# Cross-attention softmax evacuation shared between two engines, tree folds, and the second layernorm's normalisation moved to the scalar engine

A Trainium2 kernel in raw Bass, reviewed for correctness before it was run.

## The reference

~~~python
import numpy as np
import jax
import jax.numpy as jnp
def _softmax(x, axis=-1):
    return jax.nn.softmax(x, axis=axis)
def _gelu(x):
    return jax.nn.gelu(x, approximate=True)
def _silu(x):
    return jax.nn.silu(x)
def _sigmoid(x):
    return jax.nn.sigmoid(x)
def _layernorm(x, axis=-1, eps=1e-05):
    m = jnp.mean(x, axis=axis, keepdims=True)
    v = jnp.var(x, axis=axis, keepdims=True)
    return (x - m) / jnp.sqrt(v + eps)
def _scatter_add(tgt, idx, src, axis=0):
    return tgt.at[idx].add(src)
def _segment_sum(src, seg, n):
    return jax.ops.segment_sum(src, seg, n)
kernel_name = 'mk_decoder_postln_d1_seqx_r8_9e42a9'
def setup_inputs(seed: int=0):
    np.random.seed(seed)
    _w = jnp.asarray
    def _rec_inputs():
        import jax
        import jax.numpy as jnp
        _rk = jax.random.key(seed)
        x = -0.0009532 + 1.001 * jax.random.normal(jax.random.fold_in(_rk, 1), (8, 128, 512), jnp.float32)
        _lenS = 128 - jax.random.randint(jax.random.fold_in(_rk, 7), (8,), 0, max(1, 128 // 4) + 1, jnp.int32)
        _lenS2 = 128 - jax.random.randint(jax.random.fold_in(_rk, 8), (8,), 0, max(1, 128 // 4) + 1, jnp.int32)
        _ctx_4096P = jax.random.normal(jax.random.fold_in(_rk, 11), (8, 16, 512), jnp.float32)
        _ctx_4096c = jax.random.dirichlet(jax.random.fold_in(_rk, 511), 0.3 * jnp.ones((16,), jnp.float32), (8, 128))
        _ctx_4096t = jnp.einsum('bsk,bkd->bsd', _ctx_4096c, _ctx_4096P)
        _ctx_4096t = _ctx_4096t * jax.lax.rsqrt(jnp.mean(jnp.square(_ctx_4096t)) + 1e-12) * 0.953939
        ctx_4096 = -0.000394068 + 0.999852 * (_ctx_4096t + 0.3 * jax.random.normal(jax.random.fold_in(_rk, 611), (8, 128, 512), jnp.float32))
        return (x, ctx_4096)
    x, ctx_4096 = _rec_inputs()
    def _L0_attn_setup():
        import jax, jax.numpy as jnp
        import numpy as np
        import math
        B, S, H = (1, 256, 512)
        NH, NKV, HD = (32, 8, 128)
        GS = 128
        WBITS = 4
        ZERO = float(2 ** (WBITS - 1))
        THETA = 10000.0
        def _dequant_matmul(x, qw, scales):
            w = (qw.astype(jnp.float32) - ZERO) * jnp.repeat(scales, GS, axis=0)
            return x @ w
        def _rope_tables(seq_len, dtype):
            inv_freq = 1.0 / THETA ** (jnp.arange(0, HD, 2, dtype=jnp.float32) / HD)
            freqs = jnp.arange(seq_len, dtype=jnp.float32)[:, None] * inv_freq
            emb = jnp.concatenate([freqs, freqs], axis=-1)
            return (jnp.cos(emb).astype(dtype), jnp.sin(emb).astype(dtype))
        def _rotate_half(x):
            x1, x2 = jnp.split(x, 2, axis=-1)
            return jnp.concatenate([-x2, x1], axis=-1)
        def _apply_rope(x, cos, sin):
            return x * cos[None, None] + _rotate_half(x) * sin[None, None]
        key = jax.random.key(seed)
        ks = jax.random.split(key, 9)
        small = lambda k, shp: jax.random.uniform(k, shp, jnp.float32) * 0.01 + 0.001
        return {'hidden_states': jax.random.normal(ks[0], (B, S, H), jnp.float32), 'scales_q': small(ks[1], (H // GS, NH * HD)), 'scales_k': small(ks[2], (H // GS, NKV * HD)), 'scales_v': small(ks[3], (H // GS, NKV * HD)), 'scales_o': small(ks[4], (NH * HD // GS, H)), 'qw_q': jax.random.randint(ks[5], (H, NH * HD), 0, 2 ** WBITS, jnp.int32), 'qw_k': jax.random.randint(ks[6], (H, NKV * HD), 0, 2 ** WBITS, jnp.int32), 'qw_v': jax.random.randint(ks[7], (H, NKV * HD), 0, 2 ** WBITS, jnp.int32), 'qw_o': jax.random.randint(ks[8], (NH * HD, H), 0, 2 ** WBITS, jnp.int32)}
    _L0_attn_all = _L0_attn_setup()
    _L0_attn_in = {k: v for k, v in _L0_attn_all.items() if k in ('scales_q', 'scales_k', 'scales_v', 'scales_o', 'qw_q', 'qw_k', 'qw_v', 'qw_o')}
    del _L0_attn_all
    def _L0_xattn_setup():
        import jax, jax.numpy as jnp
        import numpy as np
        B, S, D = (2, 197, 512)
        HEADS = 16
        key = jax.random.key(seed)
        ks = jax.random.split(key, 9)
        inp = {'q': jax.random.normal(ks[0], (B, S, D), dtype=jnp.float32), 'v': jax.random.normal(ks[1], (B, S, D), dtype=jnp.float32), 'k': jax.random.normal(ks[2], (B, S, D), dtype=jnp.float32), 'Wq': jax.random.normal(ks[3], (D, D), dtype=jnp.float32) * 0.02, 'bq': jax.random.normal(ks[4], (D,), dtype=jnp.float32) * 0.02, 'Wk': jax.random.normal(ks[5], (D, D), dtype=jnp.float32) * 0.02, 'bk': jax.random.normal(ks[6], (D,), dtype=jnp.float32) * 0.02, 'Wv': jax.random.normal(ks[7], (D, D), dtype=jnp.float32) * 0.02, 'bv': jax.random.normal(ks[8], (D,), dtype=jnp.float32) * 0.02, 'head_num': HEADS}
        return inp
    _L0_xattn_all = _L0_xattn_setup()
    _L0_xattn_in = {k: v for k, v in _L0_xattn_all.items() if k in ('Wq', 'bq', 'Wk', 'bk', 'Wv', 'bv')}
    del _L0_xattn_all
    def _L0_ffn_setup():
        import jax, jax.numpy as jnp
        import numpy as np
        B, S, IN, OUT = (4, 256, 512, 512)
        E, K, R = (8, 2, 16)
        CAP_FACTOR = 3.0
        ALPHA = 1.0 / R
        LN_EPS = 1e-05
        key = jax.random.key(seed)
        ks = jax.random.split(key, 6)
        return {'x': jax.random.normal(ks[0], (B, S, IN), dtype=jnp.float32), 'weight': jax.random.normal(ks[1], (OUT, IN), dtype=jnp.float32) * 0.02, 'lora_A': jax.random.normal(ks[2], (E, IN, R), dtype=jnp.float32) / np.sqrt(R), 'lora_B': jax.random.normal(ks[3], (E, R, OUT), dtype=jnp.float32) * 0.02, 'gw1': jax.random.normal(ks[4], (4 * E, IN), dtype=jnp.float32) * 0.02, 'gb1': jnp.zeros((4 * E,), dtype=jnp.float32), 'ln_gamma': jnp.ones((4 * E,), dtype=jnp.float32), 'ln_beta': jnp.zeros((4 * E,), dtype=jnp.float32), 'gw2': jax.random.normal(ks[5], (E, 4 * E), dtype=jnp.float32) * 0.02, 'gb2': jnp.zeros((E,), dtype=jnp.float32)}
    _L0_ffn_all = _L0_ffn_setup()
    _L0_ffn_in = {k: v for k, v in _L0_ffn_all.items() if k in ('weight', 'lora_A', 'lora_B', 'gw1', 'gb1', 'ln_gamma', 'ln_beta', 'gw2', 'gb2')}
    del _L0_ffn_all
    return {'x': x, 'ctx_4096': ctx_4096, 'L0_attn_scales_q': _L0_attn_in['scales_q'], 'L0_attn_scales_k': _L0_attn_in['scales_k'], 'L0_attn_scales_v': _L0_attn_in['scales_v'], 'L0_attn_scales_o': _L0_attn_in['scales_o'], 'L0_attn_qw_q': _L0_attn_in['qw_q'], 'L0_attn_qw_k': _L0_attn_in['qw_k'], 'L0_attn_qw_v': _L0_attn_in['qw_v'], 'L0_attn_qw_o': _L0_attn_in['qw_o'], 'L0_xattn_Wq': _L0_xattn_in['Wq'], 'L0_xattn_bq': _L0_xattn_in['bq'], 'L0_xattn_Wk': _L0_xattn_in['Wk'], 'L0_xattn_bk': _L0_xattn_in['bk'], 'L0_xattn_Wv': _L0_xattn_in['Wv'], 'L0_xattn_bv': _L0_xattn_in['bv'], 'L0_ffn_weight': _L0_ffn_in['weight'], 'L0_ffn_lora_A': _L0_ffn_in['lora_A'], 'L0_ffn_lora_B': _L0_ffn_in['lora_B'], 'L0_ffn_gw1': _L0_ffn_in['gw1'], 'L0_ffn_gb1': _L0_ffn_in['gb1'], 'L0_ffn_ln_gamma': _L0_ffn_in['ln_gamma'], 'L0_ffn_ln_beta': _L0_ffn_in['ln_beta'], 'L0_ffn_gw2': _L0_ffn_in['gw2'], 'L0_ffn_gb2': _L0_ffn_in['gb2']}
def reference(x, ctx_4096, L0_attn_scales_q, L0_attn_scales_k, L0_attn_scales_v, L0_attn_scales_o, L0_attn_qw_q, L0_attn_qw_k, L0_attn_qw_v, L0_attn_qw_o, L0_xattn_Wq, L0_xattn_bq, L0_xattn_Wk, L0_xattn_bk, L0_xattn_Wv, L0_xattn_bv, L0_ffn_weight, L0_ffn_lora_A, L0_ffn_lora_B, L0_ffn_gw1, L0_ffn_gb1, L0_ffn_ln_gamma, L0_ffn_ln_beta, L0_ffn_gw2, L0_ffn_gb2):
    import jax
    import jax.numpy as jnp
    def _L0_attn_ref(hidden_states, scales_q, scales_k, scales_v, scales_o, qw_q, qw_k, qw_v, qw_o):
        import jax, jax.numpy as jnp
        import numpy as np
        import math
        B, S, H = (1, 256, 512)
        NH, NKV, HD = (32, 8, 128)
        GS = 128
        WBITS = 4
        ZERO = float(2 ** (WBITS - 1))
        THETA = 10000.0
        def _dequant_matmul(x, qw, scales):
            w = (qw.astype(jnp.float32) - ZERO) * jnp.repeat(scales, GS, axis=0)
            return x @ w
        def _rope_tables(seq_len, dtype):
            inv_freq = 1.0 / THETA ** (jnp.arange(0, HD, 2, dtype=jnp.float32) / HD)
            freqs = jnp.arange(seq_len, dtype=jnp.float32)[:, None] * inv_freq
            emb = jnp.concatenate([freqs, freqs], axis=-1)
            return (jnp.cos(emb).astype(dtype), jnp.sin(emb).astype(dtype))
        def _rotate_half(x):
            x1, x2 = jnp.split(x, 2, axis=-1)
            return jnp.concatenate([-x2, x1], axis=-1)
        def _apply_rope(x, cos, sin):
            return x * cos[None, None] + _rotate_half(x) * sin[None, None]
        b, s, _ = hidden_states.shape
        q = _dequant_matmul(hidden_states, qw_q, scales_q).reshape(b, s, NH, HD).transpose(0, 2, 1, 3)
        k = _dequant_matmul(hidden_states, qw_k, scales_k).reshape(b, s, NKV, HD).transpose(0, 2, 1, 3)
        v = _dequant_matmul(hidden_states, qw_v, scales_v).reshape(b, s, NKV, HD).transpose(0, 2, 1, 3)
        cos, sin = _rope_tables(s, hidden_states.dtype)
        q = _apply_rope(q, cos, sin)
        k = _apply_rope(k, cos, sin)
        rep = NH // NKV
        k = jnp.repeat(k, rep, axis=1)
        v = jnp.repeat(v, rep, axis=1)
        scores = jnp.einsum('bhqd,bhkd->bhqk', q, k) / math.sqrt(HD)
        causal = jnp.tril(jnp.ones((s, s), dtype=bool))
        scores = jnp.where(causal[None, None], scores, jnp.finfo(scores.dtype).min)
        attn = jax.nn.softmax(scores.astype(jnp.float32), axis=-1).astype(q.dtype)
        ctx = jnp.einsum('bhqk,bhkd->bhqd', attn, v)
        ctx = ctx.transpose(0, 2, 1, 3).reshape(b, s, NH * HD)
        return _dequant_matmul(ctx, qw_o, scales_o)
    def _L0_xattn_ref(q, v, k, Wq, bq, Wk, bk, Wv, bv, head_num):
        import jax, jax.numpy as jnp
        import numpy as np
        B, S, D = (2, 197, 512)
        HEADS = 16
        b, s, _ = q.shape
        hide = Wq.shape[0]
        hd = hide // head_num
        def proj(x, W, bias):
            y = x @ W.T + bias
            return y.reshape(b, s, head_num, hd).transpose(0, 2, 1, 3).reshape(b * head_num, s, hd)
        Q = proj(q, Wq, bq)
        K = proj(k, Wk, bk)
        V = proj(v, Wv, bv)
        scores = jnp.einsum('bqd,bkd->bqk', Q, K) / jnp.sqrt(jnp.asarray(hd, jnp.float32))
        attn = jax.nn.softmax(scores, axis=0)
        res = jnp.einsum('bqk,bkd->bqd', attn, V)
        out = res.reshape(b, head_num, s, hd).transpose(0, 2, 3, 1).reshape(b, s, hd * head_num)
        return out
    def _L0_ffn_ref(x, weight, lora_A, lora_B, gw1, gb1, ln_gamma, ln_beta, gw2, gb2):
        import jax, jax.numpy as jnp
        import numpy as np
        B, S, IN, OUT = (4, 256, 512, 512)
        E, K, R = (8, 2, 16)
        CAP_FACTOR = 3.0
        ALPHA = 1.0 / R
        LN_EPS = 1e-05
        orig_shape = x.shape
        xf = x.reshape(-1, orig_shape[-1])
        N = xf.shape[0]
        capacity = int(CAP_FACTOR * N / E)
        h = xf @ gw1.T + gb1
        mu = jnp.mean(h, axis=-1, keepdims=True)
        var = jnp.mean((h - mu) ** 2, axis=-1, keepdims=True)
        h = (h - mu) * jax.lax.rsqrt(var + LN_EPS) * ln_gamma + ln_beta
        h = jax.nn.relu(h)
        gates = h @ gw2.T + gb2
        top_v, top_i = jax.lax.top_k(gates, K)
        top_g = jax.nn.softmax(top_v, axis=-1)
        onehot = (top_i[..., None] == jnp.arange(E)).astype(xf.dtype)
        counts = onehot.sum(axis=0)
        allowed = (counts <= capacity).astype(xf.dtype)
        w = jnp.einsum('nke,nk,ke->ne', onehot, top_g, allowed)
        main = xf @ weight.T
        tmp = jnp.einsum('ni,eir->enr', xf, lora_A)
        tmp = tmp * w.T[:, :, None]
        lora = jnp.einsum('enr,ero->no', tmp, lora_B) * ALPHA
        out = main + lora
        return out.reshape(*orig_shape[:-1], weight.shape[0])
    x = _layernorm(x + _L0_attn_ref(x, L0_attn_scales_q, L0_attn_scales_k, L0_attn_scales_v, L0_attn_scales_o, L0_attn_qw_q, L0_attn_qw_k, L0_attn_qw_v, L0_attn_qw_o), axis=-1)
    x = _layernorm(x + _L0_xattn_ref(x, ctx_4096, ctx_4096, L0_xattn_Wq, L0_xattn_bq, L0_xattn_Wk, L0_xattn_bk, L0_xattn_Wv, L0_xattn_bv, 16), axis=-1)
    x = _layernorm(x + _L0_ffn_ref(x, L0_ffn_weight, L0_ffn_lora_A, L0_ffn_lora_B, L0_ffn_gw1, L0_ffn_gb1, L0_ffn_ln_gamma, L0_ffn_ln_beta, L0_ffn_gw2, L0_ffn_gb2), axis=-1)
    return x
_drawn_inputs = setup_inputs
def setup_inputs(seed=0):
    import zlib
    import numpy as np
    out = dict(_drawn_inputs(seed))
    spreads = {'L0_ffn_gb1': (0.0, 0.8),
     'L0_ffn_ln_gamma': (1.0, 0.6),
     'L0_ffn_ln_beta': (0.0, 0.8),
     'L0_ffn_gb2': (0.0, 0.472)}
    factors = {'L0_xattn_bq': 8.0,
     'L0_xattn_bk': 8.0,
     'L0_xattn_bv': 3.137,
     'L0_ffn_lora_A': 4.85,
     'L0_ffn_lora_B': 4.846,
     'L0_ffn_gw1': 5.479,
     'L0_ffn_gw2': 5.433}
    for name, (base, spread) in spreads.items():
        noise = np.random.default_rng([zlib.crc32(name.encode()), seed]).standard_normal(out[name].shape)
        drawn = base * np.exp(spread * noise) if base else spread * noise
        out[name] = jnp.asarray(drawn.astype(out[name].dtype))
    for name, factor in factors.items():
        out[name] = (out[name] * factor).astype(out[name].dtype)
    return out
~~~

## The kernel before

This version passed the check below.

Parts that the change does not touch are left out, as marked.

~~~python
from contextlib import ExitStack
import numpy as np
import concourse.bass as bass
from concourse import mybir
F32 = mybir.dt.float32
F32R = mybir.dt.float32r
BF16 = mybir.dt.bfloat16
I32 = mybir.dt.int32
U32 = mybir.dt.uint32
ALU = mybir.AluOpType
ACT = mybir.ActivationFunctionType
AX = mybir.AxisListType
P = 128
NB = 8
T = NB * P
D = 512
KC = D // P
NKV = 8
QPK = 4
NT = 2 + QPK
HALF = T // 2
LOW = P // 2
SC = 2 * (P + LOW)
BPH = NB // 2
ZERO = 8.0
SCALE = 1.0 / float(np.sqrt(P))
NEG = -3.0e38
XH = 16
XD = D // XH
XSCALE = 1.0 / float(np.sqrt(XD))
E = 8
R = 16
ER = E * R
GH = 4 * E
CAPACITY = float(int(3.0 * T / E))
ALPHA = 1.0 / R
EPS = 1e-5
LN_GROUPS = [[(0, 2), (2, 2), (4, 2), (6, 2)], [(0, 2), (2, 2), (4, 2), (6, 2)], [(0, 2), (2, 2), (4, 2), (6, 1), (7, 1)]]
UNITS = 24
UNIT_ORDER = list(range(UNITS))
SHARED = [0, 1, 4, 5]
SLOT = [4, 5, 6, 7, 0, 1, 2, 3]
APART = 5
ROPE_TILES = [0, 2, 3, 4, 5]
POOL_WEIGHTS = [0, 1, 2]
ACT_WEIGHTS = [3, 4, 5]
ARENA = 32768
HEADS_AT = 20480
OUTS = QPK * KC
RING = 3
LAST = 2 * NKV - 1
PRODUCTS = (
    "G0 G1 G2 G3 G4 G5 G6 G7 G8 O0 G9 O1 G10 G11 G12 G13 O2 O3 G14 G15 G16 O4 O5 G17 O6 G18 G19 O7 G20 O8 G21 "
    "O9 G22 G23 O10 O11 O12 O13 O14 O15").split()
FIRST_TILES = [0, 2, 3, 4, 5, 1]
FIRST_SUMS = "0.1 0.2 2.1 0.3 2.2 3.1 2.3 3.2 4.1 3.3 4.2 5.1 4.3 5.2 1.1 5.3 1.2 1.3".split()
TURNS = "V T0 T1 W0 T2 T3 W1".split()
def wait(eng, sem, value):
    if isinstance(value, int) and value <= 0:
        return
    eng.wait_ge(sem, value)
def build(nc, t, out):
    with ExitStack() as ctx:
        def sb(name, shape, dt=F32):
            return ctx.enter_context(nc.sbuf_tensor(name, shape, dt))
        def sem(name):
            return ctx.enter_context(nc.semaphore(name))
        with ExitStack() as first:
            x_hi = first.enter_context(nc.sbuf_tensor("x_hi", [P, KC, T], F32R))
            x_lo = first.enter_context(nc.sbuf_tensor("x_lo", [P, KC, T], F32R))
        late = sb("late", [P, 2 * KC * T])
        with ExitStack() as first:
            w_sb = first.enter_context(nc.sbuf_tensor("w_sb", [P, NT, KC, P], F32R))
# ... lines 74 to 84 left out
        with ExitStack() as first:
            first.enter_context(nc.sbuf_tensor("before_heads", [P, HEADS_AT], F32))
            heads_hi = first.enter_context(nc.sbuf_tensor("heads_hi", [P, 2, QPK, HALF], F32R))
            heads_lo = first.enter_context(nc.sbuf_tensor("heads_lo", [P, 2, QPK, HALF], F32R))
# ... lines 89 to 206 left out
        w_b = carve(D)
        params = sb("params", [P, 3 * GH + E + E])
        gb1_b = params[:, 0:GH]
        gamma_b = params[:, GH:2 * GH]
        beta_b = params[:, 2 * GH:3 * GH]
        gb2_b = params[:, 3 * GH:3 * GH + E]
        numbers = params[:, 3 * GH + E:3 * GH + 2 * E]
        gw2_t = sb("gw2_t", [GH, E])
        bias_qk = sb("bias_qk", [P, 2 * KC])
        ones = sb("ones", [P, P])
        minus_half = sb("minus_half", [P, NB])
        stats = sb("stats", [P, NB, 6])
        mean_var = sb("mean_var", [P, NB, 2])
        var_eps = sb("var_eps", [P, NB])
        rstd = sb("rstd", [P, NB])
        ps = ctx.enter_context(nc.psum_tensor("ps", [P, 8, 512], F32))
        banks = [ps[:, i, :] for i in range(8)]
        product_ps = [banks[0], banks[1], banks[2], banks[7]]
        first_ps = [0, 1, 2, 7, 3, 4]
        score_ps = banks[3:5]
        turn_ps = banks[5]
        pv_ps = [banks[6], banks[5]]
        def heads_of(n):
            return pv_ps[n % 2].rearrange("p (l h q) -> p h l q", l=2, q=LOW)
        consts_in = sem("consts_in")
        x_in = [[sem(f"x_{half}_{g}_in") for g in range(KC)] for half in range(2)]
        w_first_in = [sem(f"w_first_{c}_in") for c in range(NT)]
        y_in = sem("y_in")
        scales_in = sem("scales_in")
        w_in = sem("w_in")
        out_scales_in = sem("out_scales_in")
# ... lines 238 to 272 left out
        part_added = sem("part_added")
        y_turned = sem("y_turned")
        y_ready = sem("y_ready")
        stored = sem("stored")
        k2_in = sem("k2_in")
        q2_in = sem("q2_in")
        ctx_in = sem("ctx_in")
        v2_in = sem("v2_in")
        params_in = sem("params_in")
        experts_in = sem("experts_in")
        ones_ready = sem("ones_ready")
        stats_done = sem("stats_done")
        tile_stats = sem("tile_stats")
        eps_added = sem("eps_added")
        rstd_ready = sem("rstd_ready")
        normed = sem("normed")
        x_turned = sem("x_turned")
        x_t_ready = sem("x_t_ready")
        proj2_done = sem("proj2_done")
        proj2_copied = sem("proj2_copied")
        scored2 = sem("scored2")
        scores2_copied = sem("scores2_copied")
        scores2_copied_too = sem("scores2_copied_too")
        shifted2 = sem("shifted2")
        apart2_ready = sem("apart2_ready")
        factor2_ready = sem("factor2_ready")
        soft_step = sem("soft_step")
        bias_seeded = sem("bias_seeded")
        exp2_done = sem("exp2_done")
        weights2_ready = sem("weights2_ready")
        pv2_done = sem("pv2_done")
# ... lines 304 to 326 left out
        GROUPS = NT * KC
        RT = len(ROPE_TILES)
        DVE_TILES = KC - 1
        def wait_weights(eng, j, c):
            if j == 0:
                wait(eng, w_ready, place(0, c) + 1)
            elif c in ACT_WEIGHTS:
                wait(eng, act_w_ready, len(ACT_WEIGHTS) * (j - 1) + ACT_WEIGHTS.index(c) + 1)
            else:
                wait(eng, w_ready, NT + len(POOL_WEIGHTS) * (j - 1) + POOL_WEIGHTS.index(c) + 1)
        def wait_all_weights(eng, j):
            wait(eng, w_ready, NT + len(POOL_WEIGHTS) * j)
            wait(eng, act_w_ready, len(ACT_WEIGHTS) * j)
        def out_by_act(u):
            return u % KC == KC - 1
        def dve_index(u):
            return DVE_TILES * (u // KC) + u % KC
        def wait_out_read(eng, p, u):
            if out_by_act(u):
                wait(eng, out_scaled, KC * p + u // KC + 1)
            else:
                wait(eng, out_added, DVE_TILES * QPK * p + dve_index(u) + 1)
        def scaled_count(p, c, g):
            if p == 0:
# ... lines 351 to 364 left out
        def raw_of(p, c):
            return raw_first[:, c, :] if p == 0 else raw[:, c % RING, :]
        def wait_group_read(eng, p, u):
            if u % KC == 0:
                wait(eng, act_scaled, NT * p + place(p, u // KC) + 1)
            else:
                wait(eng, dve_scaled, scaled_count(p, u // KC, u % KC))
        def out_bank(p, u):
            if p == LAST - 1:
# ... lines 374 to 416 left out
            return banks[6 if b % 2 == 0 else 4]
        def x_cut_bank(g):
            return banks[6 if g % 2 == 0 else 5]
        def turn_y_bank(b):
            return banks[(1, 2, 7)[b % 3]] if b < BPH else banks[5 + b % 2]
        def turn2_bank(layer, b):
            if layer == 1:
                return banks[5]
            return banks[3 + b % 2] if b < BPH else banks[5 + b % 2]
        def proj2_bank(i):
            if i < KC:
                return banks[0]
            if i < 2 * KC:
                return banks[(3, 4, 0, 1)[i - KC]]
            return banks[i % 3]
        def wait_scores2_copied(eng, count):
            wait(eng, scores2_copied, count)
            wait(eng, scores2_copied_too, len([b for b in range(count) if b in SHARED]))
        def scores2_banks(b):
            return ps[:, 4 * (b % 2):4 * (b % 2) + 4, :]
        def rope_index(p, c):
            return RT * (p - 1) + ROPE_TILES.index(c)
        def wait_ring(eng, p, c):
            if p == 0:
                return
            if c == RING + 1:
                wait(eng, v_turned, p + 1)
            elif c >= RING:
                wait(eng, cos_done, rope_index(p, c - RING) + 1)
                wait(eng, sin_done, rope_index(p, c - RING) + 1)
            elif p > 1:
                wait(eng, cos_done, rope_index(p - 1, c + RING) + 1)
                wait(eng, sin_done, rope_index(p - 1, c + RING) + 1)
        @block.sync
        def _(sp):
# ... lines 452 to 503 left out
            W_PIECES = [(0, 1), (2,), (3,), (4,), (5,)]
# ... lines 505 to 539 left out
        def _(pool):
# ... lines 541 to 569 left out
            def phase(f):
# ... lines 571 to 581 left out
                def weights(c):
                    if load and f // 2 + 1 < NKV:
                        wait(pool, w_in, 16 * NT * (f // 2 + 1))
                        wait(pool, group_done, GROUPS * (f + 1) + KC * (c + 1))
                        convert(f // 2 + 1, c)
                def outs(*products):
# ... lines 588 to 610 left out
                outs(11, 15)
            pool.wait_ge(consts_in, 16)
            def first_cos(c):
                i = ROPE_TILES.index(c)
                wait(pool, dve_scaled, summed_count(0, c))
                nc.gpsimd.tensor_tensor(by_pair(cos_first[:, i, :]), by_pair(raw_first[:, c, :]),
                                        every_pair(cos_of(c)), ALU.mult).then_inc(first_cos_done[i], 1)
            def first_sin(c):
                i = ROPE_TILES.index(c)
                wait(pool, first_turned_in[i], 32)
                nc.gpsimd.tensor_tensor(by_pair(turned_first[:, i, :]), by_pair(turned_first[:, i, :]),
                                        every_pair(sin_of(c)), ALU.mult).then_inc(first_sin_done[i], 1)
            def first_total(c):
                i = ROPE_TILES.index(c)
                wait(pool, first_cos_done[i], 1)
                wait(pool, first_sin_done[i], 1)
                dst = by_block(k_t[:, 0:HALF]) if c == 0 else q_out(c - 2, 0)
                nc.gpsimd.tensor_tensor(dst, by_block(cos_first[:, i, :]), by_block(turned_first[:, i, :]),
                                        ALU.add).then_inc(rotated, 1)
            first_cos(0)
            first_cos(2)
# ... lines 632 to 637 left out
            phase(0)
            pool.wait_ge(y_in, 16 * BPH)
            for f in range(1, LAST):
                phase(f)
            for u in (3, 7, 11, 15):
                add_part(LAST - 1, u)
            nc.gpsimd.memset(minus_half[:, :], -0.5).then_inc(ones_ready, 1)
            nc.gpsimd.memset(ones[:, :], 1.0).then_inc(ones_ready, 1)
            pool.wait_ge(ones_ready, 2)
            groups = 0
            def inverse_deviation(layer, first, count):
                nonlocal groups
                groups += 1
                pool.wait_ge(tile_stats, layer * NB + first + count)
                nc.gpsimd.tensor_scalar(var_eps[:, first:first + count], mean_var[:, first:first + count, 1], EPS, 1.0,
                                        ALU.add, ALU.mult).then_inc(eps_added, 1)
                pool.wait_ge(eps_added, groups)
                nc.gpsimd.tensor_tensor(rstd[:, first:first + count], var_eps[:, first:first + count],
                                        minus_half[:, 0:count], ALU.pow).then_inc(rstd_ready, 1)
            inverse_deviation(0, 0, 2)
            inverse_deviation(0, 2, 2)
            for u in (3, 7, 11, 15):
                add_part(LAST, u)
            inverse_deviation(0, 4, 2)
            inverse_deviation(0, 6, 2)
            for first, count in LN_GROUPS[1]:
                inverse_deviation(1, first, count)
            pool.wait_ge(gate_var, 1)
            nc.gpsimd.tensor_tensor(g_rstd, g_var, minus_half[:, :], ALU.pow).then_inc(gate_rstd, 1)
            for first, count in LN_GROUPS[2]:
                inverse_deviation(2, first, count)
        @block.scalar
        def _(act):
            def cut_x(half, g):
                act.wait_ge(x_in[half][g], 16)
                nc.scalar.activation(x_hi[:, g, half * HALF:(half + 1) * HALF],
                                     x_stage[:, half, g, :], ACT.Copy).then_inc(x_hi_ready, 1)
            def first_weights(c):
                act.wait_ge(w_first_in[c], 16)
                nc.scalar.activation(w_sb[:, c], w_int[:, c], ACT.Copy, bias=-ZERO).then_inc(w_ready, 1)
            cut_x(0, 0)
            first_weights(0)
            for g in range(1, KC):
                cut_x(0, g)
            act.wait_ge(scales_in, 16)
            def scale_group(p, c):
                wait(act, group_done, GROUPS * p + KC * place(p, c) + 1)
                wait_ring(act, p, c)
                nc.scalar.activation(raw_of(p, c), group_bank(p, KC * c), ACT.Copy,
                                     scale=scale_of(p // 2, c, 0)).then_inc(act_scaled, 1)
            def exps(n):
                s = n % BPH
# ... lines 690 to 696 left out
            def seed_mask(n):
                s = n % 2
                wait(act, exp_done, n - 1)
                act.wait_ge(mask_ready, 4)
                nc.scalar.activation(score_ps[s][:, 0:SC], mask_of(s), ACT.Copy).then_inc(mask_seeded, 1)
            def normalise(n):
                s = n % BPH
# ... lines 704 to 708 left out
            def copy_probs(n):
                part = slice(2 * P, 6 * P) if n % 2 else slice(0, 2 * P)
                wait(act, probs_turned, n + 1)
                wait(act, pv_done, n // 2)
                nc.scalar.activation(probs_t[:, part], turn_ps[:, 0:4 * P if n % 2 else 2 * P], ACT.Copy).then_inc(probs_t_ready, 1)
            def copy_heads(n):
                p, b = n // BPH, n % NB
                half, q = b // BPH, slice((b % BPH) * P, (b % BPH + 1) * P)
                wait(act, pv_done, n // 2 + 1)
                wait(act, out_done, OUTS * (p - 1))
                nc.scalar.activation(heads_by_block(heads_hi[:, half, :, q]), heads_of(n), ACT.Copy).then_inc(heads_hi_ready, 1)
            def scale_out(p, u):
                k = KC * p + u // KC
                wait(act, out_done, OUTS * p + u + 1)
                wait(act, part_added, k - 1)
                nc.scalar.activation(out_part[:, k % 2, :], out_bank(p, u), ACT.Copy,
                                     scale=out_scale_of(p // 2, u)).then_inc(out_scaled, 1)
            def copy_v(p):
                half = p % 2
                wait(act, v_turned, p + 1)
                wait(act, pv_done, 2 * (p - 1))
                nc.scalar.activation(v_sb[:, half * BPH:(half + 1) * BPH, :].rearrange("p b d -> p (b d)"),
                                     turn_ps[:, :], ACT.Copy).then_inc(v_ready, 1)
            def copy_k2(i):
                n, half = i % KC, i // (2 * KC)
                act.wait_ge(proj2_done, UNIT_ORDER.index(i) + 1)
                nc.scalar.activation(k2_halves[half][:, n, :], proj2_bank(i), ACT.Identity,
                                     bias=bias_qk[:, 4 + n:5 + n]).then_inc(proj2_copied, 1)
            def convert(j, c):
                wait(act, w_in, 16 * NT * j)
                wait(act, group_done, GROUPS * (2 * j - 1) + KC * (c + 1))
                nc.scalar.activation(w_sb[:, c], w_int[:, c], ACT.Copy, bias=-ZERO).then_inc(act_w_ready, 1)
            def convert_wo(j, h):
                wait(act, wo_in, 16 * QPK * (j + 1))
                wait(act, out_done, OUTS * (2 * j - 1) + KC * (h + 1))
                nc.scalar.activation(wo_sb[:, h, :], wo_int[:, h, :], ACT.Copy, bias=-ZERO).then_inc(wo_ready, 1)
            def phase(f):
                n = BPH * f
# ... lines 747 to 814 left out
            def copy_x_lo(g):
                act.wait_ge(x_cut, g + 1)
                nc.scalar.activation(x_lo[:, g, HALF:], x_cut_bank(g), ACT.Copy).then_inc(x_lo_ready, 1)
            first_weights(2)
            scale_group(0, 0)
# ... lines 820 to 822 left out
            act.wait_ge(consts_in, 16)
            nc.scalar.activation(minus_ident[:, :], ident, ACT.Copy, scale=-1.0).then_inc(mask_ready, 1)
            scale_group(0, 3)
            first_weights(5)
            nc.scalar.activation(ident_b[:, :], ident, ACT.Copy).then_inc(mask_ready, 1)
            scale_group(0, 4)
            first_weights(1)
# ... lines 830 to 837 left out
            nc.scalar.activation(mask_b[:, 0:4 * LOW].rearrange("p (a k) -> p a k", k=P), mask.unsqueeze(1).broadcast_to([P, 2, P]),
                                 ACT.Copy).then_inc(mask_ready, 1)
            nc.scalar.activation(mask_b[:, 4 * LOW:7 * LOW].rearrange("p (a k) -> p a k", k=LOW),
                                 mask[:, 0:LOW].unsqueeze(1).broadcast_to([P, 3, LOW]), ACT.Copy).then_inc(mask_ready, 1)
            copy_x_lo(2)
            copy_x_lo(3)
# ... lines 844 to 849 left out
            def copy_y(b):
                act.wait_ge(y_turned, b + 1)
                nc.scalar.activation(y[:, b, :], turn_y_bank(b), ACT.Copy).then_inc(y_ready, 1)
            def copy_x_t(layer, b, dst):
                act.wait_ge(x_turned, layer * NB + b + 1)
                at = b if layer == 1 else b % BPH
                nc.scalar.activation(dst[:, :, at * P:(at + 1) * P],
                                     turn2_bank(layer, b).rearrange("p (c q) -> p c q", c=KC), ACT.Copy).then_inc(x_t_ready, 1)
            def copy_q2(i):
                n, half = i % KC, i // (2 * KC + KC)
                act.wait_ge(proj2_done, UNIT_ORDER.index(i) + 1)
                nc.scalar.activation(q2_halves[half][:, n, :], proj2_bank(i), ACT.Identity,
                                     bias=bias_qk[:, n:n + 1]).then_inc(proj2_copied, 1)
            def copy_scores2(b):
                act.wait_ge(scored2, b + 1)
                part = slice(0, 2 if b in SHARED else 4)
                nc.scalar.activation(xs[:, SLOT[b], 0:512 * part.stop], scores2_banks(b)[:, part, :].rearrange("p a n -> p (a n)"),
                                     ACT.Copy).then_inc(scores2_copied, 1)
            def exps2(b):
                act.wait_ge(shifted2, b + 1)
                nc.scalar.activation(xs[:, SLOT[b], :], xs[:, SLOT[b], :], ACT.Exp, scale=XSCALE).then_inc(exp2_done, 1)
            def seed_bias(b):
                i = 4 * KC + b
                wait(act, proj2_copied, i - 2)
                nc.scalar.activation(proj2_bank(i), bias_v, ACT.Copy).then_inc(bias_seeded, 1)
            def copy_v2(b):
                i = 4 * KC + b
                act.wait_ge(proj2_done, UNIT_ORDER.index(i) + 1)
                nc.scalar.activation(v2[:, b, :], proj2_bank(i), ACT.Copy).then_inc(proj2_copied, 1)
            n = BPH * LAST
            exps(n)
            seed_mask(n + 2)
            scale_out(LAST - 1, 3)
            copy_k2(0)
# ... lines 884 to 943 left out
            act.wait_ge(apart2_ready, 1)
            nc.scalar.activation(x_c, x_c, ACT.Exp, scale=XSCALE).then_inc(factor2_ready, 1)
            exps2(4)
            copy_v2(1)
            seed_bias(4)
            exps2(5)
            exps2(6)
            copy_v2(2)
            seed_bias(5)
            exps2(7)
            for b in range(3, NB):
                copy_v2(b)
                if b + 3 < NB:
                    seed_bias(b + 3)
            def copy_att(b):
                act.wait_ge(pv2_done, b + 1)
                wait(act, att_turned, b - 1)
                nc.scalar.activation(att_t[:, b % 2, :], att_bank(b), ACT.Copy).then_inc(att_copied, 1)
            for b in range(5):
                copy_att(b)
            copy_x_t(1, 0, x3_t)
            copy_x_t(1, 1, x3_t)
            copy_att(5)
            copy_att(6)
            copy_x_t(1, 2, x3_t)
            copy_x_t(1, 3, x3_t)
            copy_att(7)
            for b in range(4, NB):
                copy_x_t(1, b, x3_t)
            for k in range(2):
                act.wait_ge(hid_turned, 1)
                nc.scalar.activation(hid_t[0:GH, k * 512:(k + 1) * 512], banks[6 + k][0:GH, :], ACT.Copy).then_inc(hid_t_ready, 1)
            act.wait_ge(diff_ready, 1)
            nc.scalar.activation(g_e2, g_diff, ACT.Exp).then_inc(e2_ready, 1)
            for k in range(2):
                act.wait_ge(tmp_turned, 1)
                nc.scalar.activation(tmp_t[:, k * 512:(k + 1) * 512], banks[6 + k], ACT.Copy).then_inc(tmp_t_ready, 1)
        @block.vector
        def _(dve):
            def cut_x(half, g):
                part = slice(half * HALF, (half + 1) * HALF)
                dve.wait_ge(x_hi_ready, KC * half + g + 1)
                nc.vector.tensor_tensor(x_lo[:, g, part], x_stage[:, half, g, :], x_hi[:, g, part].bitcast(F32),
                                        ALU.subtract).then_inc(x_lo_ready, 1)
# ... lines 988 to 991 left out
            def add_group(p, c, g):
# ... lines 993 to 998 left out
                nc.vector.scalar_tensor_tensor(acc, group_bank(p, KC * c + g), scale_of(p // 2, c, g), acc,
                                               ALU.mult, ALU.add).then_inc(dve_scaled, 1)
            def maxima(n):
                s, bank = n % BPH, score_ps[n % 2]
# ... lines 1003 to 1005 left out
                nc.vector.tensor_reduce(neg_max[:, s, 2:4], bank[:, 2 * P:SC].rearrange("p (h k) -> p h k", k=LOW),
                                        AX.X, ALU.max, negate=True).then_inc(max_done, 1)
            def inverse(n):
                s = n % BPH
# ... lines 1010 to 1017 left out
            def add_out(p, u):
# ... lines 1019 to 1022 left out
                nc.vector.scalar_tensor_tensor(dst, by_tile(out_bank(p, u)), out_scale_of(p // 2, u), dst,
                                               ALU.mult, ALU.add).then_inc(out_added, 1)
            def phase(f):
                n = BPH * f
                def add_groups(c, *groups):
                    if f < LAST:
                        for g in groups:
# ... lines 1030 to 1083 left out
            def first_sin(c):
                i = ROPE_TILES.index(c)
                wait(dve, first_turned_in[i], 32)
                nc.vector.tensor_tensor(by_pair(turned_first[:, i, :]), by_pair(turned_first[:, i, :]),
                                        every_pair(sin_of(c)), ALU.mult).then_inc(first_sin_done[i], 1)
            def first_total(c):
                i = ROPE_TILES.index(c)
                wait(dve, first_cos_done[i], 1)
                wait(dve, first_sin_done[i], 1)
                nc.vector.tensor_tensor(q_out(c - 2, 0), by_block(cos_first[:, i, :]), by_block(turned_first[:, i, :]),
                                        ALU.add).then_inc(rotated, 1)
            for name in FIRST_SUMS:
                first_sum(name)
# ... lines 1097 to 1109 left out
            def layernorm_stats(layer, first, count, after=None, value=0):
                for b in range(first, first + count):
                    if after is not None:
                        dve.wait_ge(after, value + b + 1)
                    nc.vector.bn_stats(stats[:, b, :], y[:, b, :]).then_inc(stats_done, 1)
                dve.wait_ge(rstd_ready, rstds)
                for b in range(first, first + count):
                    dve.wait_ge(stats_done, layer * NB + b + 1)
                    nc.vector.bn_aggr(mean_var[:, b, :], stats[:, b, :]).then_inc(tile_stats, 1)
            def layernorm_apply(layer, first, count):
                nonlocal rstds
                rstds += 1
                dve.wait_ge(rstd_ready, rstds)
                dve.wait_ge(tile_stats, layer * NB + first + count)
                for b in range(first, first + count):
                    nc.vector.tensor_scalar(y[:, b, :], y[:, b, :], mean_var[:, b, 0:1], rstd[:, b:b + 1],
                                            ALU.subtract, ALU.mult).then_inc(normed, 1)
            def outs_before(*products):
                for u in products:
# ... lines 1129 to 1154 left out
                    add_out(LAST, u)
            for first, count in LN_GROUPS[0][2:]:
                layernorm_stats(0, first, count, y_ready)
                layernorm_apply(0, first, count)
            soft_steps = 0
            def step(ins):
                nonlocal soft_steps
                soft_steps += 1
                ins.then_inc(soft_step, 1)
                dve.wait_ge(soft_step, soft_steps)
            def over_groups(v):
                return v.unsqueeze(1).broadcast_to([P, 16, P])
            def by_group(v):
                return v.rearrange("p (g q) -> p g q", q=P)
            def fold(v, op, dst):
                step(nc.vector.tensor_reduce(dst, v.rearrange("p (g q) -> p q g", q=P), AX.X, op))
            def copy_half(b):
                dve.wait_ge(scored2, b + 1)
                nc.vector.tensor_copy(xs[:, SLOT[b], 1024:2048], scores2_banks(b)[:, 2:4, :].rearrange("p a n -> p (a n)")
                                      ).then_inc(scores2_copied_too, 1)
            def maximum2(h):
                for b in range(BPH * h, BPH * (h + 1)):
                    if b in SHARED:
                        copy_half(b)
                for b in range(BPH * h + 1, BPH * (h + 1)):
                    maximum_with(h, b)
                fold(x_max, ALU.max, x_m[h])
            def maximum_with(h, b):
                first = BPH * h
                wait_scores2_copied(dve, b + 1)
                step(nc.vector.tensor_tensor(x_max, xs[:, SLOT[b], :], xs[:, SLOT[first], :] if b == first + 1 else x_max,
                                             ALU.max))
            def shift(h, *tiles):
                for b in tiles or range(BPH * h, BPH * (h + 1)):
                    nc.vector.tensor_tensor(by_group(xs[:, SLOT[b], :]), by_group(xs[:, SLOT[b], :]), over_groups(x_m[h]),
                                            ALU.subtract).then_inc(shifted2, 1)
            def add_exps(h):
                first = BPH * h
                for b in range(first + 1, first + BPH):
                    dve.wait_ge(exp2_done, b + 1)
                    step(nc.vector.tensor_tensor(x_sum, xs[:, SLOT[b], :], xs[:, SLOT[first], :] if b == first + 1 else x_sum,
                                                 ALU.add))
                fold(x_sum, ALU.add, x_s[h])
            maximum2(0)
            shift(0)
            add_exps(0)
            maximum2(1)
            step(nc.vector.tensor_tensor(x_m[1], x_m[1], x_m[0], ALU.max))
            nc.vector.tensor_tensor(x_c, x_m[0], x_m[1], ALU.subtract).then_inc(apart2_ready, 1)
            shift(1)
# ... lines 1205 to 1210 left out
            def weigh(b):
                nc.vector.tensor_tensor(by_group(xs[:, SLOT[b], :]), by_group(xs[:, SLOT[b], :]), over_groups(x_r[b // BPH]),
                                        ALU.mult).then_inc(weights2_ready, 1)
            def add_attended(b):
                dve.wait_ge(att_turned, b + 1)
                nc.vector.tensor_tensor(y[:, b, :].rearrange("p (d h) -> p d h", h=XH),
                                        banks[7].rearrange("p (h d) -> p d h", h=XH),
                                        y[:, b, :].rearrange("p (d h) -> p d h", h=XH), ALU.add).then_inc(attended2, 1)
            def add_main(b):
                dve.wait_ge(main_done, b + 1)
                nc.vector.tensor_tensor(y[:, b, :], banks[3 + b % 2], y[:, b, :], ALU.add).then_inc(main_added, 1)
            dve.wait_ge(normed, NB)
            weigh(0)
            weigh(1)
            for b in range(2, NB):
                weigh(b)
                add_attended(b - 2)
                if b % 2 == 1:
                    layernorm_stats(1, b - 3, 2, attended2)
                elif b > 2:
                    layernorm_apply(1, b - 4, 2)
            add_attended(6)
            layernorm_apply(1, 4, 2)
            add_attended(7)
            layernorm_stats(1, 6, 2, attended2)
            layernorm_apply(1, 6, 2)
            steps = 0
            def then(ins):
                nonlocal steps
                steps += 1
                ins.then_inc(gate_step, 1)
                dve.wait_ge(gate_step, steps)
            def tiles_of(v, n):
                return v.unsqueeze(1).broadcast_to([P, NB, n])
            def across(v, n):
                return v.unsqueeze(2).broadcast_to([P, NB, n])
            dve.wait_ge(params_in, 64)
            def first_products(k):
                count = min(3, NB - 3 * k)
                return ps[:, k, 0:count * (GH + ER)].rearrange("p (b c) -> p b c", b=count), slice(3 * k, 3 * k + count), count
            for k in range(3):
# ... lines 1252 to 1260 left out
            then(nc.vector.tensor_reduce(g_var, hid_sq, AX.X, ALU.add))
            nc.vector.tensor_scalar(g_var, g_var, 1.0 / GH, EPS, ALU.mult, ALU.add).then_inc(gate_var, 1)
            add_main(0)
            dve.wait_ge(gate_rstd, 1)
            then(nc.vector.tensor_tensor(hid, hid, across(g_rstd, GH), ALU.mult))
            then(nc.vector.tensor_tensor(hid, hid, tiles_of(gamma_b, GH), ALU.mult))
            then(nc.vector.tensor_tensor(hid, hid, tiles_of(beta_b, GH), ALU.add))
            nc.vector.tensor_scalar(hid, hid, 0.0, None, ALU.max).then_inc(hid_ready, 1)
            add_main(1)
            add_main(2)
# ... lines 1271 to 1298 left out
            for k in range(3):
                products, tiles, count = first_products(k)
                nc.vector.tensor_tensor(tmp[:, tiles, :].rearrange("p b (e r) -> p b e r", r=R),
                                        products[:, :, GH:].rearrange("p b (e r) -> p b e r", r=R),
                                        w_exp[:, tiles, :].unsqueeze(3).broadcast_to([P, count, E, R]),
                                        ALU.mult).then_inc(tmp_ready, 1)
            add_main(4)
            for k, (first, count) in enumerate(LN_GROUPS[2]):
                for b in range(first, first + count):
                    if b < APART:
                        dve.wait_ge(lora_done, b + 1)
                        dve.wait_ge(main_added, b + 1)
                        nc.vector.tensor_tensor(y[:, b, :], banks[b % 3], y[:, b, :], ALU.add).then_inc(lora_added, 1)
                    elif b > APART:
                        add_main(b)
# ... lines 1314 to 1323 left out
        def _(pe):
# ... lines 1325 to 1622 left out
            for b in range(NB):
                values(b)
            def attend(b):
                pe.wait_ge(weights2_ready, b + 1)
                pe.wait_ge(proj2_copied, 4 * KC + b + 1)
# ... lines 1628 to 1633 left out
                mm.then_inc(pv2_done, 1)
            def turn_att(b):
                pe.wait_ge(att_copied, b + 1)
                wait(pe, attended2, b)
# ... lines 1638 to 1651 left out
                                          start=(g == 0), stop=(g == KC - 1 and not with_lora))
                if not with_lora:
                    mm.then_inc(main_done, 1)
            def add_lora(b):
                pe.wait_ge(tmp_t_ready, b // 4 + 1)
                nc.tensor.matmul(banks[3 + b % 2], tmp_t[:, b * P:(b + 1) * P], w_b[:, :],
                                 start=False, stop=True).then_inc(main_done, 1)
            attend(0)
            attend(1)
            turn_att(0)
            attend(2)
            turn_att(1)
            attend(3)
            turn_att(2)
            attend(4)
            turn_x(1, 0)
            turn_att(3)
            turn_x(1, 1)
            pe.wait_ge(experts_in, 48)
            gate_and_lora(0)
            attend(5)
            turn_att(4)
            gate_and_lora(1)
            attend(6)
            turn_x(1, 2)
            turn_att(5)
            turn_x(1, 3)
            gate_and_lora(2)
            attend(7)
            turn_att(6)
            gate_and_lora(3)
            turn_att(7)
            turn_x(1, 4)
            turn_x(1, 5)
            gate_and_lora(4)
            gate_and_lora(5)
            turn_x(1, 6)
            turn_x(1, 7)
            gate_and_lora(6)
            gate_and_lora(7)
            main(0)
            main(1)
            pe.wait_ge(hid_ready, 1)
            pe.wait_ge(attended2, NB)
            for b in range(NB):
                mm = nc.tensor.transpose(banks[6 + b // 4][0:GH, (b % 4) * P:(b % 4 + 1) * P], hid[:, b, :], ident)
            mm.then_inc(hid_turned, 1)
# ... lines 1699 to 1779 left out
def kernel(**inputs):
# ... lines 1781 to 1784 left out
    t = {k[3:]: nc.dram_tensor(k, v.shape, mybir.dt.from_np(v.dtype), kind="ExternalInput").ap() for k, v in arrays.items()}
    out = nc.dram_tensor("out", (P, NB, D), F32, kind="ExternalOutput").ap()
# ... lines 1787 to 1790 left out
~~~

## The change

The change shortens the Vector engine's critical path through the cross-attention block. For score tiles 5, 6 and 7 the Vector engine takes its running maximum of the upper half straight from PSUM, and the Scalar engine copies that half to SBUF afterwards. The 16-group folds become trees of contiguous elementwise operations instead of one strided reduction. The second layernorm is applied on the Scalar engine as `y * rstd + shift2`, with `shift2 = -mean * rstd` made on the Pool engine, and the Tensor and Scalar orders are rearranged to fit.

~~~diff
--- before.py
+++ after.py
@@ -37,9 +37,11 @@
 EPS = 1e-5
 LN_GROUPS = [[(0, 2), (2, 2), (4, 2), (6, 2)], [(0, 2), (2, 2), (4, 2), (6, 2)], [(0, 2), (2, 2), (4, 2), (6, 1), (7, 1)]]
 UNITS = 24
 UNIT_ORDER = list(range(UNITS))
-SHARED = [0, 1, 4, 5]
+SHARED = [0, 1, 4]
+CROSSED = [5, 6, 7]
+READ_TOO = SHARED + CROSSED
 SLOT = [4, 5, 6, 7, 0, 1, 2, 3]
 APART = 5
 ROPE_TILES = [0, 2, 3, 4, 5]
 POOL_WEIGHTS = [0, 1, 2]
@@ -218,8 +220,10 @@
         stats = sb("stats", [P, NB, 6])
         mean_var = sb("mean_var", [P, NB, 2])
         var_eps = sb("var_eps", [P, NB])
         rstd = sb("rstd", [P, NB])
+        minus_mean = sb("minus_mean", [P, NB])
+        shift2 = sb("shift2", [P, NB])
         ps = ctx.enter_context(nc.psum_tensor("ps", [P, 8, 512], F32))
         banks = [ps[:, i, :] for i in range(8)]
         product_ps = [banks[0], banks[1], banks[2], banks[7]]
         first_ps = [0, 1, 2, 7, 3, 4]
@@ -284,8 +288,10 @@
         stats_done = sem("stats_done")
         tile_stats = sem("tile_stats")
         eps_added = sem("eps_added")
         rstd_ready = sem("rstd_ready")
+        mean_turned = sem("mean_turned")
+        shift_ready = sem("shift_ready")
         normed = sem("normed")
         x_turned = sem("x_turned")
         x_t_ready = sem("x_t_ready")
         proj2_done = sem("proj2_done")
@@ -428,11 +434,13 @@
                 return banks[0]
             if i < 2 * KC:
                 return banks[(3, 4, 0, 1)[i - KC]]
             return banks[i % 3]
+        def act_copies(count):
+            return count + len([b for b in CROSSED if b < count])
         def wait_scores2_copied(eng, count):
-            wait(eng, scores2_copied, count)
-            wait(eng, scores2_copied_too, len([b for b in range(count) if b in SHARED]))
+            wait(eng, scores2_copied, act_copies(count))
+            wait(eng, scores2_copied_too, len([b for b in READ_TOO if b < count]))
         def scores2_banks(b):
             return ps[:, 4 * (b % 2):4 * (b % 2) + 4, :]
         def rope_index(p, c):
             return RT * (p - 1) + ROPE_TILES.index(c)
@@ -659,10 +667,17 @@
             for u in (3, 7, 11, 15):
                 add_part(LAST, u)
             inverse_deviation(0, 4, 2)
             inverse_deviation(0, 6, 2)
-            for first, count in LN_GROUPS[1]:
+            for i, (first, count) in enumerate(LN_GROUPS[1]):
+                pool.wait_ge(tile_stats, NB + first + count)
+                nc.gpsimd.tensor_scalar(minus_mean[:, first:first + count], mean_var[:, first:first + count, 0], 0.0, -1.0,
+                                        ALU.add, ALU.mult).then_inc(mean_turned, 1)
                 inverse_deviation(1, first, count)
+                pool.wait_ge(mean_turned, i + 1)
+                pool.wait_ge(rstd_ready, groups)
+                nc.gpsimd.tensor_tensor(shift2[:, first:first + count], minus_mean[:, first:first + count],
+                                        rstd[:, first:first + count], ALU.mult).then_inc(shift_ready, 1)
             pool.wait_ge(gate_var, 1)
             nc.gpsimd.tensor_tensor(g_rstd, g_var, minus_half[:, :], ALU.pow).then_inc(gate_rstd, 1)
             for first, count in LN_GROUPS[2]:
                 inverse_deviation(2, first, count)
@@ -861,11 +876,15 @@
                 nc.scalar.activation(q2_halves[half][:, n, :], proj2_bank(i), ACT.Identity,
                                      bias=bias_qk[:, n:n + 1]).then_inc(proj2_copied, 1)
             def copy_scores2(b):
                 act.wait_ge(scored2, b + 1)
-                part = slice(0, 2 if b in SHARED else 4)
+                part = slice(0, 2 if b in READ_TOO else 4)
                 nc.scalar.activation(xs[:, SLOT[b], 0:512 * part.stop], scores2_banks(b)[:, part, :].rearrange("p a n -> p (a n)"),
                                      ACT.Copy).then_inc(scores2_copied, 1)
+                if b in CROSSED:
+                    act.wait_ge(scores2_copied_too, READ_TOO.index(b) + 1)
+                    nc.scalar.activation(xs[:, SLOT[b], 1024:2048], scores2_banks(b)[:, 2:4, :].rearrange("p a n -> p (a n)"),
+                                         ACT.Copy).then_inc(scores2_copied, 1)
             def exps2(b):
                 act.wait_ge(shifted2, b + 1)
                 nc.scalar.activation(xs[:, SLOT[b], :], xs[:, SLOT[b], :], ACT.Exp, scale=XSCALE).then_inc(exp2_done, 1)
             def seed_bias(b):
@@ -958,19 +977,31 @@
             def copy_att(b):
                 act.wait_ge(pv2_done, b + 1)
                 wait(act, att_turned, b - 1)
                 nc.scalar.activation(att_t[:, b % 2, :], att_bank(b), ACT.Copy).then_inc(att_copied, 1)
+            def normalise2(i):
+                first, count = LN_GROUPS[1][i]
+                act.wait_ge(shift_ready, i + 1)
+                for b in range(first, first + count):
+                    nc.scalar.activation(y[:, b, :], y[:, b, :], ACT.Identity, bias=shift2[:, b:b + 1],
+                                         scale=rstd[:, b:b + 1]).then_inc(normed, 1)
             for b in range(5):
                 copy_att(b)
+            normalise2(0)
+            copy_att(5)
             copy_x_t(1, 0, x3_t)
             copy_x_t(1, 1, x3_t)
-            copy_att(5)
             copy_att(6)
+            normalise2(1)
+            copy_att(7)
             copy_x_t(1, 2, x3_t)
             copy_x_t(1, 3, x3_t)
-            copy_att(7)
-            for b in range(4, NB):
-                copy_x_t(1, b, x3_t)
+            normalise2(2)
+            copy_x_t(1, 4, x3_t)
+            copy_x_t(1, 5, x3_t)
+            normalise2(3)
+            copy_x_t(1, 6, x3_t)
+            copy_x_t(1, 7, x3_t)
             for k in range(2):
                 act.wait_ge(hid_turned, 1)
                 nc.scalar.activation(hid_t[0:GH, k * 512:(k + 1) * 512], banks[6 + k][0:GH, :], ACT.Copy).then_inc(hid_t_ready, 1)
             act.wait_ge(diff_ready, 1)
@@ -1166,9 +1197,11 @@
                 return v.unsqueeze(1).broadcast_to([P, 16, P])
             def by_group(v):
                 return v.rearrange("p (g q) -> p g q", q=P)
             def fold(v, op, dst):
-                step(nc.vector.tensor_reduce(dst, v.rearrange("p (g q) -> p q g", q=P), AX.X, op))
+                for n in (1024, 512, 256):
+                    step(nc.vector.tensor_tensor(v[:, 0:n], v[:, 0:n], v[:, n:2 * n], op))
+                step(nc.vector.tensor_tensor(dst, v[:, 0:P], v[:, P:2 * P], op))
             def copy_half(b):
                 dve.wait_ge(scored2, b + 1)
                 nc.vector.tensor_copy(xs[:, SLOT[b], 1024:2048], scores2_banks(b)[:, 2:4, :].rearrange("p a n -> p (a n)")
                                       ).then_inc(scores2_copied_too, 1)
@@ -1176,17 +1209,32 @@
                 for b in range(BPH * h, BPH * (h + 1)):
                     if b in SHARED:
                         copy_half(b)
                 for b in range(BPH * h + 1, BPH * (h + 1)):
-                    maximum_with(h, b)
+                    if b in CROSSED:
+                        maximum_crossed(h, b)
+                    else:
+                        maximum_with(h, b)
                 fold(x_max, ALU.max, x_m[h])
             def maximum_with(h, b):
                 first = BPH * h
                 wait_scores2_copied(dve, b + 1)
                 step(nc.vector.tensor_tensor(x_max, xs[:, SLOT[b], :], xs[:, SLOT[first], :] if b == first + 1 else x_max,
                                              ALU.max))
+            def maximum_crossed(h, b):
+                first = BPH * h
+                other = xs[:, SLOT[first], :] if b == first + 1 else x_max
+                if b == first + 1:
+                    wait_scores2_copied(dve, first + 1)
+                dve.wait_ge(scored2, b + 1)
+                nc.vector.tensor_tensor(x_max[:, 1024:2048], scores2_banks(b)[:, 2:4, :].rearrange("p a n -> p (a n)"),
+                                        other[:, 1024:2048], ALU.max).then_inc(scores2_copied_too, 1)
+                dve.wait_ge(scores2_copied, act_copies(b) + 1)
+                step(nc.vector.tensor_tensor(x_max[:, 0:1024], xs[:, SLOT[b], 0:1024], other[:, 0:1024], ALU.max))
+                dve.wait_ge(scores2_copied_too, READ_TOO.index(b) + 1)
             def shift(h, *tiles):
                 for b in tiles or range(BPH * h, BPH * (h + 1)):
+                    dve.wait_ge(scores2_copied, act_copies(b + 1))
                     nc.vector.tensor_tensor(by_group(xs[:, SLOT[b], :]), by_group(xs[:, SLOT[b], :]), over_groups(x_m[h]),
                                             ALU.subtract).then_inc(shifted2, 1)
             def add_exps(h):
                 first = BPH * h
@@ -1226,15 +1274,12 @@
                 weigh(b)
                 add_attended(b - 2)
                 if b % 2 == 1:
                     layernorm_stats(1, b - 3, 2, attended2)
-                elif b > 2:
-                    layernorm_apply(1, b - 4, 2)
             add_attended(6)
-            layernorm_apply(1, 4, 2)
             add_attended(7)
             layernorm_stats(1, 6, 2, attended2)
-            layernorm_apply(1, 6, 2)
+            rstds += len(LN_GROUPS[1])
             steps = 0
             def then(ins):
                 nonlocal steps
                 steps += 1
@@ -1663,25 +1708,25 @@
             turn_att(1)
             attend(3)
             turn_att(2)
             attend(4)
+            turn_att(3)
+            pe.wait_ge(experts_in, 48)
+            attend(5)
             turn_x(1, 0)
-            turn_att(3)
+            turn_att(4)
             turn_x(1, 1)
-            pe.wait_ge(experts_in, 48)
             gate_and_lora(0)
-            attend(5)
-            turn_att(4)
+            attend(6)
+            turn_att(5)
             gate_and_lora(1)
-            attend(6)
+            attend(7)
             turn_x(1, 2)
-            turn_att(5)
+            turn_att(6)
             turn_x(1, 3)
             gate_and_lora(2)
-            attend(7)
-            turn_att(6)
+            turn_att(7)
             gate_and_lora(3)
-            turn_att(7)
             turn_x(1, 4)
             turn_x(1, 5)
             gate_and_lora(4)
             gate_and_lora(5)
~~~

## The check

The check is the build for the chip, then a run in the instruction-level simulator with its race detector on. The run must end, and the outputs must be finite and agree with the reference within bounds. The ways it can end:

A. it passes
B. a data race: two accesses to the same memory (SBUF, PSUM or DRAM) that nothing orders, a PSUM bank conflict among them
C. a semaphore race: a wait that different increments can meet, or an increment or clear that is not ordered with a wait and can change what the wait sees
D. deadlock or hang: instructions wait on each other for ever, whether the build finds the cycle, the simulator stops, or the run times out
E. NaN or inf turns up in an output or on the way
F. wrong values: finite, but they differ from the reference by more than the check allows
G. a read of memory that was never written or still holds another tile's data, or an access out of bounds
H. the build refuses the kernel: no space, an operand or instruction that the hardware rules do not allow, or a check of the builder such as low-precision accumulation
I. the chip stops the program with an error

## The review, before the run

**Score counters.** ACT now increments `scores2_copied` once for tiles 0 to 4 and twice for 5, 6 and 7. `act_copies` gives 5, 7, 9, 11 for counts 5 to 8, which agrees. DVE increments `scores2_copied_too` in the order 0, 1, 4, 5, 6, 7, so `READ_TOO.index(b) + 1` is 4, 5, 6 for the crossed tiles. The first-half waits `act_copies(b) + 1` are 6, 8, 10, which also agrees. Counts of zero or below are still skipped by `wait`.

**Score banks.** For tile 5, DVE reads banks 6 and 7 while ACT reads 4 and 5. ACT reads 6 and 7 only after `act.wait_ge(scores2_copied_too, ...)`. The PSUM page of the Trainium skill makes even two simultaneous reads of one bank by different engines an error, so this wait is required, and it is present. A PE reuse guarded by `wait_scores2_copied(pe, 6)` needs 7 ACT and 4 DVE increments, so both readers are finished. `seed_bias` follows tile 6's second copy on ACT, which itself follows DVE's read.

**x_max and xs.** The upper-half write is awaited by the trailing `scores2_copied_too` wait, and the lower half by `step`. Each is complete before the next tile or the fold. `shift` waits `act_copies(b + 1)`, so the late upper-half copy has landed before the in-place subtraction.

**Fold.** 2048 to 1024, 512, 256, 128 combines entries that are equal modulo 128, as the old reduction did. Each level is awaited. It destroys `v`, but `x_max` and `x_sum` are rebuilt before their next use.

**Layernorm hand-off.** DVE `bn_stats`, then `bn_aggr`, then `tile_stats`, then Pool, then `shift_ready`, then ACT. Pool waits `mean_turned` (i + 1) and `rstd_ready` (5 to 8) before the product. ACT's in-place write of `y` follows DVE's add and statistics. Signs are right: y·rstd − mean·rstd.

**rstds.** It stays at 4 through layer 1, so `bn_aggr` no longer waits for earlier layer-1 groups, but the groups use disjoint columns. `rstds += len(LN_GROUPS[1])` restores 8, and layer 2 needs 9 to 13 as before.

**normed.** DVE supplies 1 to 8, ACT 9 to 16, DVE 17 to 24. ACT's increments depend on statistics taken after `dve.wait_ge(normed, NB)`. Layer 2 follows the PE main products, which come after the layer-1 turns and copies. That same chain protects the reuse of `y`, `mean_var` and `rstd`.

**Attention order, traced for a cycle.**
- `normalise2(0)` needs `add_attended(1)`, so `turn_att(1)`, long past.
- `copy_att(5)` needs `attend(5)`, which now precedes `turn_x(1, 0)`.
- `turn_x(1, 1)` can need bank 5 emptied by `copy_x_t(1, 0)`, which follows `copy_att(5)`.
- `normalise2(1)` needs `add_attended(3)`, and `turn_att(3)` is earlier.
- `copy_att(7)` needs `attend(7)` and `att_turned` 6; both precede `turn_x(1, 3)`, which needs `copy_x_t(1, 2)`.
- Groups 2 and 3 come after all attends. No cycle appears.

**Legality.** `maximum_crossed` has one PSUM and one SBUF input, within the one-PSUM-input limit. Pool touches only SBUF. The new tensors cost 64 bytes per partition. The rounding changes are fp32-sized; expert selection near a tie is a small risk.

**Least trusted place.** The wait inside `copy_scores2`. ACT now blocks in `copy_scores2(5)` until DVE reaches `maximum_crossed(1, 5)`, which follows `add_exps(0)`, which needs `exps2(0)` to `exps2(3)` from ACT. If the unseen ACT sequence issues copy 5 before `exps2(3)`, the kernel hangs. The old code allowed that order for tile 5. For tile 6 it did not, because PE's scoring needed DVE's half of tile 4. Sharing tiles 4 and 5 between both engines suggests that they are copied after the first half's exponentials, when both engines are free. That is inference, not a visible line.

Chances: A 74%, B 5%, C 2%, D 13%, E 1%, F 2%, G 1%, H 2%, I 0%.

Forecast: A.

## The result

The version passed the check. It also gave the right result on a Trainium2 chip.

## Which parts matter

Each of these was run through the same check:

- the change without its part at lines 663 to 868 (from `for first, count in LN_GROUPS[1]:`) of the kernel before: failed with a data race ("PsumBankConflict: PSUM bank conflict (core 0): DVE READ(ps) and the earlier Activation READ(ps) both use PSUM bank 6, partitions 0-31, and nothing orders them: the earlier instruction is Activation instruction #995 and engine DVE is only synchronized with Activation instructions through #994. Two engines may not access one 2048-byte PSUM bank within the same 32-partition quadrant at the same time, reads included and whether or not their bytes overlap (here partitions 0-127 on Activation and 0-127 on DVE): the bank is one single-ported RAM per partition a")
- the change without its part at lines 1180 to 1189 (from `maximum_with(h, b)`) of the kernel before: deadlocked ("DeadlockException: Deadlock detected! / simulate(): machine quiescent with 20 timeline(s) still parked — deadlock: /   core 0 I-1485: parked on SemWait { wait: SyncWait { sync_type: semaphore, id: 179, ant_name: Some("tile_stats"), wait_mode: sem_ge_imm, wait_value: Some(10), wait_reg: None }, receive_overhead_ns: 35 }")

## Why

The version passed, so the waits it kept and added were enough for the built instruction order. Two runs with a part left out show that it fails without either of those parts.

**The crossed score banks.** For tiles 5, 6 and 7, DVE reads the upper two banks from PSUM after `dve.wait_ge(scored2, b + 1)`, with no wait for ACT's copies of that tile. Two things in `copy_scores2` keep ACT away:
- `part = slice(0, 2 if b in READ_TOO else 4)` limits the first copy to the lower two banks.
- `act.wait_ge(scores2_copied_too, READ_TOO.index(b) + 1)` holds the second copy until DVE has read.

The run without lines 663 to 868 lost both, and reported two reads of PSUM bank 6, by Activation and DVE, with "nothing orders them". That fits an odd crossed tile: `scores2_banks(b)` gives odd tiles banks 4 to 7, and the old `copy_scores2` read all four for a tile outside `SHARED`. The report names no tile, so this match is an inference.

**The counters.** `scores2_copied` reaches 5 after tiles 0 to 4, then gains two per crossed tile. The run without lines 1180 to 1189 lost `maximum_crossed` and the new wait in `shift`.
- On ACT, `copy_scores2(5)` issues the lower copy, bringing the count to 6. It then waits for `scores2_copied_too` to reach 4.
- On DVE, `copy_half(4)` brings that semaphore to 3. Then `maximum_with(1, 5)` waits for `scores2_copied` to reach `act_copies(6)`, which is 7.
- The seventh increment is ACT's upper copy, which stands behind ACT's wait. The fourth DVE increment no longer exists.

ACT and DVE therefore stop by this count. The printed instruction is on neither: its wait is `tile_stats` at 10. Pool asks for that as `NB + first + count` = 8 + 0 + 2, and DVE would meet it only after `maximum2(1)`. It is a consequence, not the origin.

**The late upper copy.** `shift` subtracts in place from `xs`, while ACT may still be writing a tile's upper half. `dve.wait_ge(scores2_copied, act_copies(b + 1))` orders them, with 11 for tile 7. DVE's last wait in `maximum_crossed` covers its own instruction, not ACT's copy. Omitting just the wait in `shift` would leave a race on tile 7's upper half of `xs` (not run); the waits on `scores2_copied` for tiles 6 and 7 already cover the upper copies of tiles 5 and 6.

**The running maximum.** The upper write of `x_max` is closed by the trailing `scores2_copied_too` wait and the lower one by `step`. Whether `step` on the later, lower-half instruction would by itself have covered the upper write was not run.

**The layernorm hand-off.** Pool waits `mean_turned` and `rstd_ready` before the product for `shift2`, and ACT waits `shift_ready`. ACT's read of `rstd` is covered too, because Pool had already waited for it. `rstds += len(LN_GROUPS[1])` restores the count of 8 before layer 2. Without that line, layer 2 would wait for 5 to 9 instead of 9 to 13, values partly met by layer 1 (not run).

**What is not settled.** The first partial run also removed Pool's `shift2` code, but only its first failure is shown, so the need for that code was not isolated. The fold, the DVE removals and the new PE and ACT orders were not run separately. The ACT order around `exps2(0)` to `exps2(3)` lies in lines left out; the pass shows that it does not hang, not what the order is.

## On a chip

This version also gave the right result on a Trainium2 chip, so nothing is left open about that run. In general the PSUM page of the Trainium skill says that colliding readers near the edge of the overlap window can get wrong data without the error being raised, so one clean chip run would not by itself prove the bank ordering. That ordering rests here on the split and the wait in `copy_scores2` and on the simulator's race detector.

## The review in hindsight

The forecast was right. The step that decided it was the PSUM trace for tile 5: DVE on banks 6 and 7, ACT on 4 and 5, then "this wait is required, and it is present". The first partial run gave exactly that kind of failure, two unordered reads of bank 6, when the split and its wait were removed together.

The counter table of 6, 8, 10 for the first-half waits and 4, 5, 6 for the crossed increments also holds. The deadlock of the second partial run fits those numbers, though its printed line shows neither ACT nor DVE.

The review placed least trust in the wait inside `copy_scores2`, and said that the ACT order it depends on was an inference. That was a fair limit, since those lines are left out above, and the pass closed the point. No real flaw in the reasoning shows.

## What to carry to other kernels

When one engine takes over a PSUM read from another, check that the two reads themselves are ordered per bank, since the PSUM page of the Trainium skill counts simultaneous reads by two engines of one bank, in the same 32-partition quadrant, as a collision. When some tiles begin to increment a semaphore twice, recompute every wait on it with real numbers, and check that each awaited increment still has an issuer. In a deadlock report, the instruction printed may be a distant consumer, so walk back through the program order to the engines that stopped first.
